# A change to a kernel

A Trainium2 kernel in raw Bass. Each change is traced through the code before it is run; then its result is given, and at the end why.

## The reference

~~~python
import numpy as np
import jax
import jax.numpy as jnp
def _softmax(x, axis=-1):
    return jax.nn.softmax(x, axis=axis)
def _gelu(x):
    return jax.nn.gelu(x, approximate=True)
def _silu(x):
    return jax.nn.silu(x)
def _sigmoid(x):
    return jax.nn.sigmoid(x)
def _layernorm(x, axis=-1, eps=1e-05):
    m = jnp.mean(x, axis=axis, keepdims=True)
    v = jnp.var(x, axis=axis, keepdims=True)
    return (x - m) / jnp.sqrt(v + eps)
def _scatter_add(tgt, idx, src, axis=0):
    return tgt.at[idx].add(src)
def _segment_sum(src, seg, n):
    return jax.ops.segment_sum(src, seg, n)
kernel_name = 'mk_adj_resnorm_d1_adj_r2_5ab0a3'
def setup_inputs(seed: int=0):
    np.random.seed(seed)
    _w = jnp.asarray
    def _rec_inputs():
        import jax
        import jax.numpy as jnp
        _gk = jax.random.key(seed)
        x = -0.0002928 + 1 * jax.random.normal(jax.random.fold_in(_gk, 1), (8192, 256), jnp.float32)
        _a = jax.random.bernoulli(jax.random.fold_in(_gk, 2), 0.00195312, (8192, 8192))
        _a = jnp.logical_or(_a, jnp.swapaxes(_a, -1, -2))
        _a = jnp.logical_or(_a, jnp.eye(8192, dtype=bool))
        _af = _a.astype(jnp.float32)
        _af = _af * jax.random.uniform(jax.random.fold_in(_gk, 3), (8192, 8192), jnp.float32, 0.05, 1)
        adj = _af
        return (x, adj)
    x, adj = _rec_inputs()
    def _L0_gnn_setup():
        import jax, jax.numpy as jnp
        import numpy as np
        EPS = 1e-08
        key = jax.random.key(seed)
        k1, k2, k3, k4 = jax.random.split(key, 4)
        N, IN, OUT = (4096, 256, 256)
        x = jax.random.normal(k1, (N, IN), dtype=jnp.float32)
        adj = jax.random.uniform(k2, (N, N), dtype=jnp.float32)
        W = jax.random.normal(k3, (OUT, IN), dtype=jnp.float32) * (1.0 / np.sqrt(IN))
        b = jax.random.normal(k4, (OUT,), dtype=jnp.float32) * 0.01
        return {'x': x, 'adj': adj, 'W': W, 'b': b}
    _L0_gnn_all = _L0_gnn_setup()
    _L0_gnn_in = {k: v for k, v in _L0_gnn_all.items() if k in ('W', 'b')}
    del _L0_gnn_all
    return {'x': x, 'adj': adj, 'L0_gnn_W': _L0_gnn_in['W'], 'L0_gnn_b': _L0_gnn_in['b']}
def reference(x, adj, L0_gnn_W, L0_gnn_b):
    import jax
    import jax.numpy as jnp
    def _L0_gnn_ref(x, adj, W, b):
        import jax, jax.numpy as jnp
        import numpy as np
        EPS = 1e-08
        deg = adj.sum(axis=1)
        dis = (deg + EPS) ** (-0.5)
        a_norm = dis[:, None] * adj * dis[None, :]
        h = a_norm @ x
        return h @ W.T + b
    x = _layernorm(x + _L0_gnn_ref(x, adj, L0_gnn_W, L0_gnn_b), axis=-1)
    return x
_drawn_inputs = setup_inputs
def setup_inputs(seed=0):
    import zlib
    import numpy as np
    out = dict(_drawn_inputs(seed))
    spreads = {}
    factors = {'L0_gnn_b': 6.272}
    for name, (base, spread) in spreads.items():
        noise = np.random.default_rng([zlib.crc32(name.encode()), seed]).standard_normal(out[name].shape)
        drawn = base * np.exp(spread * noise) if base else spread * noise
        out[name] = jnp.asarray(drawn.astype(out[name].dtype))
    for name, factor in factors.items():
        out[name] = (out[name] * factor).astype(out[name].dtype)
    return out
~~~

## The kernel

This version passes the check below. Lines that stand in the diff are not repeated here, as marked.

~~~python
import concourse.bass as bass
from concourse import mybir
from concourse.alu_op_type import AluOpType as ALU
from contextlib import ExitStack
F32 = mybir.dt.float32
F32R = mybir.dt.float32r
ACT = mybir.ActivationFunctionType
AX_X = mybir.AxisListType.X
P = 128
N = 8192
D = 256
Q = 32
PANELS = N // P
TILES = 8
CHUNKS = PANELS // TILES
GROUPS = CHUNKS
CW = TILES * P
QUARTERS = 4
QW = N // QUARTERS
QT = QW // P
ROWGROUPS = P // Q
RING = 3
DEG_EPS = 1e-8
# ... lines 24 to 42 stand in the diff
    ctx = ExitStack()
    with ctx:
        def sb(name, shape, dt=F32):
            return ctx.enter_context(nc.sbuf_tensor(name, shape, dt))
        def sem(name):
            return ctx.enter_context(nc.semaphore(name))
        raw = sb("raw", [P, QUARTERS, QW])
        tr = sb("tr", [P, 2, CW])
        hi = sb("hi", [P, RING, CW], F32R)
        lo = sb("lo", [P, RING, CW], F32R)
        y = sb("y", [P, PANELS, 2 * D], F32R)
        wt_sb = sb("wt_sb", [P, 2, D])
        xt_sb = sb("xt_sb", [P, 2, P])
        bias_sb = sb("bias_sb", [P, D])
        same_row = sb("same_row", [P, Q])
        minus_half = sb("minus_half", [P, 1])
        ones = sb("ones", [P, 1])
        sums = sb("sums", [P, 2, QUARTERS, ROWGROUPS])
        row_sum = sb("row_sum", [P, ROWGROUPS])
        spread = sb("spread", [P, ROWGROUPS, Q])
# ... lines 63 to 70 stand in the diff
        var_eps = sb("var_eps", [P, 1])
        rstd = sb("rstd", [P, 1])
        prod = ctx.enter_context(nc.psum_tensor("prod", [P, 2, 2 * D], F32))
        y_ps = ctx.enter_context(nc.psum_tensor("y_ps", [P, 2 * D], F32))
# ... lines 75 to 81 stand in the diff
        consts_made = sem("consts_made")
        summed = [sem(f"summed{k}") for k in range(QUARTERS)]
        transposed = sem("transposed")
        hi_done = sem("hi_done")
        lo_done = sem("lo_done")
        chunk_used = sem("chunk_used")
        row_sum_done = sem("row_sum_done")
        spread_done = sem("spread_done")
        fold_done = sem("fold_done")
        deg_done = sem("deg_done")
        dis_done = sem("dis_done")
        y_ps_done = sem("y_ps_done")
        y_hi_done = sem("y_hi_done")
        y_done = sem("y_done")
        half_read = sem("half_read")
        prod_read = sem("prod_read")
        spill_out = sem("spill_out")
        res_done = sem("res_done")
        z_done = sem("z_done")
        stats_done = sem("stats_done")
        mean_var_done = sem("mean_var_done")
# ... lines 103 to 124 stand in the diff
                sp.dma_start(raw[:, k, :], adj_rows[p, k, :, :]).then_inc(rows_in[k], 16)
            def wait_quarter_used(g, p, q, k):
                wait_apart(sp, summed[k], p + 1)
                if g > 2 * k:
                    wait_apart(sp, transposed, rows_base(g) + q * g + min(g, 2 * k + 2))
            for k in range(QUARTERS):
                load_quarter(0, k)
            for g in range(GROUPS):
                last = g == GROUPS - 1
                with sp.Fori(0, TILES - 1 if last else TILES) as q:
                    p = g * TILES + q
# ... lines 136 to 155 stand in the diff
            pool.dma_start(bias_sb[:, :], bias).then_inc(const_in, 16)
            pool.dma_start(xt_sb[:, :, :], x_t[0, :, :, :]).then_inc(xt_in, 16)
            pool.memset(minus_half[:, :], -0.5).then_inc(consts_made, 1)
            pool.memset(ones[:, :], 1.0).then_inc(consts_made, 1)
            pool.memset(same_row[:, :], 0.0).then_inc(consts_made, 1)
            for a in range(ROWGROUPS):
                pool.wait_ge(consts_made, 3 + a)
                pool.affine_select(out=same_row[:, :], in_=same_row[:, :], compare_op=ALU.not_equal, fill=1.0,
                                   base=-Q * a, pattern=[[-1, Q]], channel_multiplier=1).then_inc(consts_made, 1)
            def powers(p):
                wait_apart(pool, deg_done, p + 1)
                pool.tensor_tensor(dis[:, bass.ds(p, 1)], deg_col[:, :], minus_half[:, :], ALU.pow)\
                    .then_inc(dis_done, 1)
            def store_partial(p):
                pool.wait_ge(prod_read, p - TILES + 1)
                pool.dma_start(partial[p, :, :], spill[:, :]).then_inc(spill_out, 16)
            def load_xt(p):
                pool.wait_ge(y_ps_done, p)
                pool.dma_start(xt_sb[:, :, :], x_t[p, :, :, :]).then_inc(xt_in, 16)
            with pool.Fori(1, TILES + 1) as p:
                powers(p - 1)
                load_xt(p)
            with pool.Fori(TILES + 1, PANELS) as p:
                powers(p - 1)
                load_xt(p)
# ... lines 181 to 230 stand in the diff
            def y_high(p):
                act.wait_ge(dis_done, p + 1)
                act.wait_ge(y_ps_done, p + 1)
                act.activation(y[:, p, 0:D], y_ps[:, 0:D], ACT.Copy, scale=dis[:, bass.ds(p, 1)])\
# ... lines 235 to 268 stand in the diff
            def transpose(g, n0, c):
                split = n0 + c - 1 if c >= 2 else n0
                if not isinstance(split, int) or split > 0:
                    dve.wait_ge(lo_done, split)
                k, h = c // 2, c % 2 * TILES
                blocks = raw[:, k, :].rearrange("p (r t c) -> p t r c", r=ROWGROUPS, c=Q)[:, h:h + TILES]
                dve.transpose(tr[:, c % 2, :].rearrange("p (t r c) -> p t r c", t=TILES, c=Q), blocks)\
                    .then_inc(transposed, 1)
            def low_part(src, n, slot):
# ... lines 278 to 286 stand in the diff
                dve.tensor_reduce(row_sum[:, :], sums[:, p % 2, :, :].rearrange("p k r -> p r k"), AX_X, ALU.add)\
                    .then_inc(row_sum_done, 1)
                dve.wait_ge(row_sum_done, p + 1)
                if not isinstance(p, int) or p > 0:
                    dve.wait_ge(fold_done, p)
                dve.tensor_tensor(spread[:, :, :], same_row[:, None, :].to_broadcast([P, ROWGROUPS, Q]),
                                  row_sum[:, :, None].to_broadcast([P, ROWGROUPS, Q]), ALU.mult)\
                    .then_inc(spread_done, 1)
            def degrees(p):
                dve.wait_ge(fold_done, p + 1)
                if not isinstance(p, int) or p > 0:
                    dve.wait_ge(dis_done, p)
                dve.tensor_scalar(deg_col[:, :], deg_ps[:, 0:1], DEG_EPS, None, ALU.add).then_inc(deg_done, 1)
            def y_low(p):
                dve.wait_ge(y_hi_done, p + 1)
                dve.scalar_tensor_tensor(out=y[:, p, D:2 * D], in0=y_ps[:, 0:D], scalar=dis[:, bass.ds(p, 1)],
                                         in1=y[:, p, 0:D].bitcast(F32), op0=ALU.mult, op1=ALU.subtract)\
                    .then_inc(y_done, 1)
            def save_partial(p, chunks):
                m = p - TILES
                dve.wait_ge(chunk_used, chunks)
                if not isinstance(m, int) or m > 0:
                    dve.wait_ge(spill_out, 16 * m)
                dve.tensor_copy(spill[:, :], prod[:, p % 2, D:2 * D]).then_inc(half_read, 1)
                dve.wait_ge(half_read, m + 1)
# ... lines 312 to 395 stand in the diff
                pe.wait_ge(spread_done, p + 1)
                if not isinstance(p, int) or p > 0:
                    pe.wait_ge(deg_done, p)
                pe.matmul(deg_ps[:, 0:1], spread[:, :, :].rearrange("p r c -> p (r c)"), ones[:, :],
                          start=True, stop=True).then_inc(fold_done, 1)
            def x_w(p):
                pe.wait_ge(xt_in, 16 * (p + 1))
                if not isinstance(p, int) or p > 0:
                    pe.wait_ge(y_done, p)
                for h in range(2):
                    ins = pe.matmul(y_ps[:, 0:D], xt_sb[:, h, :], wt_sb[:, h, :], start=h == 0, stop=h == 1)
                ins.then_inc(y_ps_done, 1)
            def multiply(bank, n, slot, c, first, last):
                pe.wait_ge(lo_done, n + 1)
                for t in range(TILES):
                    tile = c * TILES + t
                    cols = slice(t * P, (t + 1) * P)
                    def by_high(stop):
                        return pe.matmul(prod[:, bank, :], hi[:, slot, cols], y[:, tile, :],
                                         start=first and t == 0, stop=stop)
                    def by_low():
                        return pe.matmul(prod[:, bank, D:2 * D], lo[:, slot, cols], y[:, tile, 0:D],
                                         start=False, stop=False)
                    if t < TILES - 1:
                        by_high(False)
                        by_low()
                    else:
                        by_low()
# ... lines 424 to 465 stand in the diff
    from concourse import mybir as _mybir
    from concourse.bass_utils import run_bass_kernel_spmd as _run
    x, adj, w, b = (_np.asarray(a) for a in (x, adj, L0_gnn_W, L0_gnn_b))
    arrays = {
        "adj_rows": _np.ascontiguousarray(
            adj.reshape(PANELS, ROWGROUPS, Q, QUARTERS, QT, ROWGROUPS, Q).transpose(0, 3, 5, 2, 1, 4, 6)
        ).reshape(PANELS, QUARTERS, P, QW),
        "adj_cols": _np.ascontiguousarray(
            adj.reshape(PANELS, P, CHUNKS, TILES, P).transpose(0, 2, 4, 3, 1)
        ).reshape(PANELS, CHUNKS, P, CW),
        "x": _np.ascontiguousarray(x),
        "x_t": _np.ascontiguousarray(x.reshape(PANELS, P, 2, P).transpose(0, 3, 2, 1)),
        "w_t": _np.ascontiguousarray(w.reshape(D, 2, P).transpose(2, 1, 0)),
        "bias": _np.ascontiguousarray(_np.broadcast_to(b, (P, D))),
    }
    nc = _bacc.Bacc("TRN2", target_bir_lowering=False, num_devices=1)
    f32 = _mybir.dt.float32
    ins = {k: nc.dram_tensor(k, a.shape, f32, kind="ExternalInput").ap() for k, a in arrays.items()}
    out = nc.dram_tensor("out", (N, D), f32, kind="ExternalOutput").ap()
    partial = nc.dram_tensor("partial", (PANELS, P, D), f32).ap()
    gnn_kernel(nc, out=out, partial=partial, **ins)
    r = _run(nc, [arrays], core_ids=[0])
    return r.results[0]["out"]
~~~

## The check

Each version is built for the chip and then run in the instruction-level simulator with its race detector on. The run must end, and the outputs must be finite and agree with the reference within bounds. A version can fail by a data race, a semaphore race, a deadlock, NaN or inf, wrong values, a read of memory that it has not written, or a refusal by the build. The simulator fills memory that was never written with NaN and refuses most reads of bytes that still belong to an earlier tile.

## Change 1, to the kernel above

~~~diff
--- before.py
+++ after.py
@@ -24,19 +24,28 @@
 NORM_EPS = 1e-5
 FIRST_CHUNKS = TILES * sum(range(GROUPS))
 FIRST_PANELS = PANELS - TILES
-LOOKBACK = 8
-def dve_sums(g):
-    return (0, 2) if g <= 2 else (0,)
+TURN = CHUNKS + 1
+FOLD_AFTER = 0
+SPREAD_AFTER, SAVE_AFTER, DEGREES_AFTER, Y_AFTER = 0, 1, 3, 5
 def rows_base(g):
     return TILES * sum(range(g))
-def cols_unroll(g):
-    return {4: 2, 5: 2, 6: 4, 7: 8}.get(g, 1)
 def cols_base(g):
-    return FIRST_CHUNKS + TILES * sum(CHUNKS - k for k in range(g))
-def back(t, turn):
-    same = [s for s in range(turn) if s % RING == t % RING]
-    earlier = [s for s in same if s < t]
-    return min(RING, t - earlier[-1] if earlier else t + turn - same[-1])
+    return FIRST_CHUNKS + TILES * TURN * g
+def ring_slot(t, period):
+    return 1 if period > 1 and period % RING == 1 and t == period - 1 else t % RING
+def ring_distances():
+    periods = [("rows", g, g) for g in range(1, GROUPS)] + [("cols", g, TURN) for g in range(GROUPS // 2)]
+    used, n, found = {}, 0, {}
+    for sweep, g, period in periods:
+        least = [RING] * period
+        for _ in range(TILES):
+            for t in range(period):
+                slot = ring_slot(t, period)
+                least[t] = min(least[t], n - used.get(slot, -RING))
+                used[slot] = n
+                n += 1
+        found[sweep, g] = least
+    return found
 def gnn_kernel(nc, adj_rows, adj_cols, x, x_t, w_t, bias, out, partial):
     x_panels = x.rearrange("(n p) d -> n p d", p=P)
     out_panels = out.rearrange("(n p) d -> n p d", p=P)
@@ -63,8 +72,9 @@
         deg_col = sb("deg_col", [P, 1])
         dis = sb("dis", [P, PANELS])
         spill = sb("spill", [P, D])
-        res = sb("res", [P, 2, D])
-        part = sb("part", [P, 2, D])
+        raw_more = sb("raw_more", [P, CW])
+        res = tr[:, 0, :].rearrange("p (i j d) -> p i j d", i=2, j=2)
+        part = tr[:, 1, :].rearrange("p (i j d) -> p i j d", i=2, j=2)
         z = sb("z", [P, 2, D])
         stats = sb("stats", [P, 6])
         mean_var = sb("mean_var", [P, 2])
@@ -75,7 +85,7 @@
         deg_ps = ctx.enter_context(nc.psum_tensor("deg_ps", [P, 2 * D], F32))
         unused = ctx.enter_context(nc.psum_tensor("unused", [P, ROWGROUPS, QW // ROWGROUPS], F32))
         rows_in = [sem(f"rows_in{k}") for k in range(QUARTERS)]
-        cols_in = [sem(f"cols_in{k}") for k in range(LOOKBACK)]
+        cols_in = [sem(f"cols_in{k}") for k in range(TURN)]
         const_in = sem("const_in")
         xt_in = sem("xt_in")
         res_in = sem("res_in")
@@ -103,22 +113,21 @@
         var_done = sem("var_done")
         rstd_done = sem("rstd_done")
         out_done = sem("out_done")
-        out_stored = sem("out_stored")
+        out_stored = [sem(f"out_stored{j}") for j in range(2)]
         block = ctx.enter_context(nc.Block())
         def wait_apart(eng, semaphore, count):
             eng.compute_val(count)
             eng.wait_ge(consts_made, 3 + ROWGROUPS)
             eng.wait_ge(semaphore, count)
         def raw_chunk(slot):
-            return raw[:, slot // 2, slot % 2 * CW:(slot % 2 + 1) * CW]
-        def cols_slot(g, t):
-            turns = [(TILES // cols_unroll(k), cols_unroll(k) * (CHUNKS - k)) for k in range(g)]
-            slot = (sum(chunks for _, chunks in turns) + t) % LOOKBACK
-            loads = start = 0
-            for n, chunks in turns:
-                loads += n * sum((start + s) % LOOKBACK == slot for s in range(chunks))
-                start += chunks
-            return slot, loads
+            return raw[:, slot // 2, slot % 2 * CW:(slot % 2 + 1) * CW] if slot < CHUNKS else raw_more[:, :]
+        distances = ring_distances()
+        def turn_chunk(g, t):
+            return (0, g + t) if t < CHUNKS - g else (1, t - 1)
+        def turn_panels(g, i):
+            return g * TILES + i, (GROUPS - 1 - g) * TILES + i
+        def res_loads(g, i):
+            return (3 * TILES if g > 0 else 0) + max(g - 1, 0) * 4 * TILES + (4 if g > 0 else 3) * (i + 1)
         @block.sync
         def _(sp):
             def load_quarter(p, k):
@@ -136,20 +145,37 @@
                     for k in range(QUARTERS):
                         wait_quarter_used(g, p, q, k)
                         load_quarter(p + 1, k)
-            def load_chunk(p, c, slot):
-                sp.dma_start(raw_chunk(slot), adj_cols[p, c, :, :]).then_inc(cols_in[slot], 16)
-            for c in range(CHUNKS):
-                if c % 2 == 0:
-                    wait_quarter_used(GROUPS - 1, PANELS - 1, TILES - 1, c // 2)
-                load_chunk(0, c, cols_slot(0, c)[0])
-            for g in range(GROUPS):
-                unroll, per_panel = cols_unroll(g), CHUNKS - g
-                turn = unroll * per_panel
-                with sp.Fori(1 if g == 0 else 0, TILES // unroll) as i:
-                    for t in range(turn):
-                        wait_apart(sp, lo_done, cols_base(g) + i * turn + t + 1 - turn)
-                        load_chunk(g * TILES + i * unroll + t // per_panel, g + t % per_panel,
-                                   cols_slot(g, t)[0])
+            def load_chunk(g, i, t):
+                j, c = turn_chunk(g, t)
+                sp.dma_start(raw_chunk(t), adj_cols[turn_panels(g, i)[j], c, :, :]).then_inc(cols_in[t], 16)
+            def load_res(g, i):
+                turn = g * TILES + i
+                if not isinstance(turn, int) or turn > 0:
+                    wait_apart(sp, res_in, 16 * res_loads(g, i - 1))
+                if not isinstance(turn, int) or turn > 1:
+                    wait_apart(sp, z_done, 2 * turn - 2)
+                for j, p in enumerate(turn_panels(g, i)):
+                    sp.dma_start(res[:, i % 2, j, :], x_panels[p, :, :]).then_inc(res_in, 16)
+                    if g > 0 or j > 0:
+                        sp.dma_start(part[:, i % 2, j, :], partial[p, :, :]).then_inc(res_in, 16)
+            load_chunk(0, 0, TURN - 1)
+            for t in range(CHUNKS):
+                if t % 2 == 0:
+                    wait_quarter_used(GROUPS - 1, PANELS - 1, TILES - 1, t // 2)
+                load_chunk(0, 0, t)
+            sp.wait_ge(lo_done, FIRST_CHUNKS)
+            sp.wait_ge(spill_out, 16 * FIRST_PANELS)
+            load_res(0, 0)
+            def load_turn(g, i):
+                for t in range(TURN):
+                    wait_apart(sp, lo_done, cols_base(g) + (i - 1) * TURN + t + 1)
+                    load_chunk(g, i, t)
+                    if t == 2:
+                        load_res(g, i)
+            load_turn(0, 1)
+            for g in range(GROUPS // 2):
+                with sp.Fori(2 if g == 0 else 0, TILES) as i:
+                    load_turn(g, i)
         @block.gpsimd
         def _(pool):
             pool.dma_start(wt_sb[:, :, :], w_t).then_inc(const_in, 16)
@@ -181,50 +207,38 @@
                 store_partial(p - 1)
             powers(PANELS - 1)
             store_partial(PANELS - 1)
-            pool.wait_ge(spill_out, 16 * FIRST_PANELS)
-            def load_res(p, with_partial):
-                pool.dma_start(res[:, p % 2, :], x_panels[p, :, :]).then_inc(res_in, 16)
-                pool.dma_start(part[:, p % 2, :], partial[p if with_partial else TILES, :, :])\
-                    .then_inc(res_in, 16)
-            def add_bias(p):
-                wait_apart(pool, res_in, 32 * (p + 1))
-                pool.tensor_tensor(res[:, p % 2, :], res[:, p % 2, :], bias_sb[:, :], ALU.add)\
-                    .then_inc(res_done, 1)
-            def finish(p):
-                pool.wait_ge(var_done, p + 1)
-                pool.tensor_tensor(rstd[:, :], var_eps[:, :], minus_half[:, :], ALU.pow).then_inc(rstd_done, 1)
-                pool.wait_ge(out_done, p + 1)
-                pool.dma_start(out_panels[p, :, :], z[:, p % 2, :]).then_inc(out_stored, 16)
-            load_res(0, False)
-            add_bias(0)
-            load_res(1, False)
-            add_bias(1)
-            with pool.Fori(0, TILES - 2) as p:
-                finish(p)
-                load_res(p + 2, False)
-                add_bias(p + 2)
-            with pool.Fori(TILES - 2, PANELS - 2) as p:
-                finish(p)
-                load_res(p + 2, True)
-                add_bias(p + 2)
-            finish(PANELS - 2)
-            finish(PANELS - 1)
-            pool.wait_ge(out_stored, 16 * PANELS)
+            def add_bias(g, i):
+                wait_apart(pool, res_in, 16 * res_loads(g, i))
+                for j in range(2):
+                    pool.tensor_tensor(res[:, i % 2, j, :], res[:, i % 2, j, :], bias_sb[:, :], ALU.add)\
+                        .then_inc(res_done, 1)
+            def finish(g, i):
+                for j, p in enumerate(turn_panels(g, i)):
+                    done = 2 * (g * TILES + i) + j + 1
+                    pool.wait_ge(var_done, done)
+                    pool.tensor_tensor(rstd[:, :], var_eps[:, :], minus_half[:, :], ALU.pow).then_inc(rstd_done, 1)
+                    pool.wait_ge(out_done, done)
+                    pool.dma_start(out_panels[p, :, :], z[:, j, :]).then_inc(out_stored[j], 16)
+            for g in range(GROUPS // 2):
+                with pool.Fori(0, TILES) as i:
+                    add_bias(g, i)
+                    finish(g, i)
+            for j in range(2):
+                pool.wait_ge(out_stored[j], 16 * PANELS // 2)
         @block.scalar
         def _(act):
-            def sum_quarter(g, p, k):
+            def sum_quarter(p, k):
                 act.wait_ge(rows_in[k], 16 * (p + 1))
-                before = [j for j in range(k) if j not in dve_sums(g)]
-                if before:
-                    act.wait_ge(summed[before[-1]], p + 1)
+                if k > 0:
+                    act.wait_ge(summed[k - 1], p + 1)
                 elif not isinstance(p, int) or p > 0:
                     act.wait_ge(summed[QUARTERS - 1], p)
                 for r in range(ROWGROUPS):
                     ins = act.activation(unused[:, r, :], raw[:, k, r * QW // ROWGROUPS:(r + 1) * QW // ROWGROUPS],
                                          ACT.Copy, accum_out=sums[:, p % 2, k, r:r + 1])
                 ins.then_inc(summed[k], 1)
-            def high_part(src, n, slot, t, turn):
-                used = n - back(t, turn) + 1
+            def high_part(src, n, slot, distance):
+                used = n - distance + 1
                 if not isinstance(used, int) or used > 0:
                     act.wait_ge(chunk_used, used)
                 act.activation(hi[:, slot, :], src, ACT.Copy).then_inc(hi_done, 1)
@@ -235,34 +249,28 @@
                     .then_inc(y_hi_done, 1)
             def rows_panel(g, q):
                 p, n0 = g * TILES + q, rows_base(g) + q * g
+                if not isinstance(p, int) or p > 1:
+                    act.wait_ge(row_sum_done, p - 1)
                 for k in range(QUARTERS):
-                    if k not in dve_sums(g):
-                        if not isinstance(p, int) or p > 1:
-                            act.wait_ge(row_sum_done, p - 1)
-                        sum_quarter(g, p, k)
+                    sum_quarter(p, k)
                     for c in range(2 * k, min(g, 2 * k + 2)):
                         act.wait_ge(transposed, n0 + c + 1)
-                        high_part(tr[:, c % 2, :], n0 + c, (ring_start + c) % RING, c, g)
-                    if k == 1 and (not isinstance(p, int) or p > 0):
+                        high_part(tr[:, c % 2, :], n0 + c, ring_slot(c, g), distances["rows", g][c])
+                    if k == 2 and (not isinstance(p, int) or p > 0):
                         y_high(p - 1)
-            ring_start = 0
             for g in range(GROUPS):
                 peeled = {0: 2, 1: 1}.get(g, 0)
                 for q in range(peeled):
                     rows_panel(g, q)
                 with act.Fori(peeled, TILES) as q:
                     rows_panel(g, q)
-                ring_start = (ring_start + g) % RING
             y_high(PANELS - 1)
-            for g in range(GROUPS):
-                unroll, per_panel = cols_unroll(g), CHUNKS - g
-                turn = unroll * per_panel
-                with act.Fori(0, TILES // unroll) as i:
-                    for t in range(turn):
-                        slot, loads = cols_slot(g, t)
-                        act.wait_ge(cols_in[slot], 16 * (loads + i + 1))
-                        high_part(raw_chunk(slot), cols_base(g) + i * turn + t, (ring_start + t) % RING, t, turn)
-                ring_start = (ring_start + turn) % RING
+            for g in range(GROUPS // 2):
+                with act.Fori(0, TILES) as i:
+                    for t in range(TURN):
+                        act.wait_ge(cols_in[t], 16 * (g * TILES + i + 1))
+                        high_part(raw_chunk(t), cols_base(g) + i * TURN + t, ring_slot(t, TURN),
+                                  distances["cols", g][t])
         @block.vector
         def _(dve):
             dve.wait_ge(consts_made, 3 + ROWGROUPS)
@@ -278,9 +286,6 @@
                 dve.wait_ge(hi_done, n + 1)
                 dve.tensor_tensor(lo[:, slot, :], src, hi[:, slot, :].bitcast(F32), ALU.subtract)\
                     .then_inc(lo_done, 1)
-            def sum_quarter(p, k):
-                dve.tensor_reduce(sums[:, p % 2, k, :], raw[:, k, :].rearrange("p (r c) -> p r c", r=ROWGROUPS),
-                                  AX_X, ALU.add).then_inc(summed[k], 1)
             def spread_sums(p):
                 for k in range(QUARTERS):
                     dve.wait_ge(summed[k], p + 1)
@@ -312,84 +317,85 @@
                 dve.tensor_tensor(spill[:, :], prod[:, p % 2, 0:D], spill[:, :], ALU.add).then_inc(prod_read, 1)
             def rows_panel(g, q, with_last, with_partial):
                 p, n0 = g * TILES + q, rows_base(g) + q * g
-                if with_last:
-                    spread_sums(p - 1)
-                for k in range(QUARTERS):
-                    dve.wait_ge(rows_in[k], 16 * (p + 1))
-                    for c in range(2 * k, min(g, 2 * k + 2)):
-                        transpose(g, n0, c)
-                        if c >= 1:
-                            low_part(tr[:, (c - 1) % 2, :], n0 + c - 1, (ring_start + c - 1) % RING)
-                    if k in dve_sums(g):
-                        sum_quarter(p, k)
-                    if k == 0 and with_last:
+                def next_transpose(c):
+                    if c % 2 == 0:
+                        dve.wait_ge(rows_in[c // 2], 16 * (p + 1))
+                    transpose(g, n0, c)
+                if g > 0:
+                    next_transpose(0)
+                for c in range(max(g, 1)):
+                    last = c >= g - 1
+                    if c + 1 < g:
+                        next_transpose(c + 1)
+                    if g > 0:
+                        low_part(tr[:, c % 2, :], n0 + c, ring_slot(c, g))
+                    if with_last and c == SPREAD_AFTER:
+                        spread_sums(p - 1)
+                    if with_partial and (c == SAVE_AFTER or last and c < SAVE_AFTER):
+                        save_partial(p - 1, n0)
+                    if with_last and (c == DEGREES_AFTER or last and c < DEGREES_AFTER):
                         degrees(p - 1)
-                if g > 0:
-                    low_part(tr[:, (g - 1) % 2, :], n0 + g - 1, (ring_start + g - 1) % RING)
-                if with_last:
-                    y_low(p - 1)
-                if with_partial:
-                    save_partial(p - 1, n0)
-            ring_start = 0
+                    if with_last and (c == Y_AFTER or last and c < Y_AFTER):
+                        y_low(p - 1)
             for g in range(GROUPS):
                 peeled = 2 if g <= 1 else 0
                 for q in range(peeled):
                     rows_panel(g, q, with_last=g + q > 0, with_partial=g * q > 0)
                 with dve.Fori(peeled, TILES) as q:
                     rows_panel(g, q, with_last=True, with_partial=g > 0)
-                ring_start = (ring_start + g) % RING
             spread_sums(PANELS - 1)
             degrees(PANELS - 1)
             y_low(PANELS - 1)
             save_partial(PANELS - 1, FIRST_CHUNKS)
-            def add_up(p, with_partial, chunks):
-                m = FIRST_PANELS + p
-                s = p % 2
+            def add_up(g, i, j):
+                p, seq = turn_panels(g, i)[j], 2 * (g * TILES + i) + j
+                m = FIRST_PANELS + seq
+                chunks = cols_base(g) + i * TURN + (CHUNKS - g if j == 0 else TURN)
+                ours = part[:, i % 2, j, :]
                 dve.wait_ge(chunk_used, chunks)
-                dve.wait_ge(res_done, p + 1)
-                if not isinstance(p, int) or p > 1:
-                    dve.wait_ge(out_stored, 16 * (p - 1))
-                if with_partial:
-                    dve.tensor_tensor(part[:, s, :], prod[:, s, D:2 * D], part[:, s, :], ALU.add)\
-                        .then_inc(half_read, 1)
+                dve.wait_ge(res_done, seq + 1)
+                if g > 0 or not isinstance(i, int) or i > 0:
+                    dve.wait_ge(out_stored[j], 16 * (g * TILES + i))
+                if g > 0 or j > 0:
+                    dve.tensor_tensor(ours, prod[:, j, D:2 * D], ours, ALU.add).then_inc(half_read, 1)
                 else:
-                    dve.tensor_copy(part[:, s, :], prod[:, s, D:2 * D]).then_inc(half_read, 1)
+                    dve.tensor_copy(ours, prod[:, j, D:2 * D]).then_inc(half_read, 1)
                 dve.wait_ge(half_read, m + 1)
-                dve.tensor_tensor(part[:, s, :], prod[:, s, 0:D], part[:, s, :], ALU.add).then_inc(prod_read, 1)
+                dve.tensor_tensor(ours, prod[:, j, 0:D], ours, ALU.add).then_inc(prod_read, 1)
                 dve.wait_ge(prod_read, m + 1)
-                dve.scalar_tensor_tensor(out=z[:, s, :], in0=part[:, s, :], scalar=dis[:, bass.ds(p, 1)],
-                                         in1=res[:, s, :], op0=ALU.mult, op1=ALU.add).then_inc(z_done, 1)
-                wait_apart(dve, z_done, p + 1)
-                dve.bn_stats(stats[:, :], z[:, s, :]).then_inc(stats_done, 1)
-                wait_apart(dve, stats_done, p + 1)
+                dve.scalar_tensor_tensor(out=z[:, j, :], in0=ours, scalar=dis[:, bass.ds(p, 1)],
+                                         in1=res[:, i % 2, j, :], op0=ALU.mult, op1=ALU.add).then_inc(z_done, 1)
+                wait_apart(dve, z_done, seq + 1)
+                dve.bn_stats(stats[:, :], z[:, j, :]).then_inc(stats_done, 1)
+                wait_apart(dve, stats_done, seq + 1)
                 dve.bn_aggr(mean_var[:, :], stats[:, :]).then_inc(mean_var_done, 1)
-                dve.wait_ge(mean_var_done, p + 1)
+                dve.wait_ge(mean_var_done, seq + 1)
                 dve.tensor_scalar(var_eps[:, :], mean_var[:, 1:2], NORM_EPS, None, ALU.add).then_inc(var_done, 1)
-            def normalise(p):
-                dve.wait_ge(rstd_done, p + 1)
-                s = p % 2
-                dve.tensor_scalar(z[:, s, :], z[:, s, :], mean_var[:, 0:1], rstd[:, :], ALU.subtract, ALU.mult)\
+            def normalise(g, i, j):
+                dve.wait_ge(rstd_done, 2 * (g * TILES + i) + j + 1)
+                dve.tensor_scalar(z[:, j, :], z[:, j, :], mean_var[:, 0:1], rstd[:, :], ALU.subtract, ALU.mult)\
                     .then_inc(out_done, 1)
-            def cols_turn(g, i, last):
-                unroll, per_panel = cols_unroll(g), CHUNKS - g
-                turn = unroll * per_panel
-                for t in range(turn):
-                    p, c = g * TILES + i * unroll + t // per_panel, t % per_panel
-                    low_part(raw_chunk(cols_slot(g, t)[0]), cols_base(g) + i * turn + t, (ring_start + t) % RING)
-                    there_is, with_partial = last if t < per_panel else (True, g > 0)
-                    if there_is and c == min(1, per_panel - 1):
-                        add_up(p - 1, with_partial, cols_base(g) + i * turn + t - c)
-                    if there_is and c == per_panel - 1:
-                        normalise(p - 1)
-            for g in range(GROUPS):
-                peeled = {0: 3, 1: 1}.get(g, 0)
-                for i in range(peeled):
-                    cols_turn(g, i, (g + i > 0, False))
-                with dve.Fori(peeled, TILES // cols_unroll(g)) as i:
-                    cols_turn(g, i, (True, g > 0))
-                ring_start = (ring_start + cols_unroll(g) * (CHUNKS - g)) % RING
-            add_up(PANELS - 1, True, cols_base(GROUPS))
-            normalise(PANELS - 1)
+            def cols_turn(g, i, with_last):
+                for t in range(TURN):
+                    low_part(raw_chunk(t), cols_base(g) + i * TURN + t, ring_slot(t, TURN))
+                    for j in range(2):
+                        end = CHUNKS - g if j == 0 else TURN
+                        for place, step in ((end + 1, add_up), (end + 2, normalise)):
+                            if place == t:
+                                step(g, i, j)
+                            elif place - TURN == t and with_last:
+                                step(g, i - 1, j)
+            for g in range(GROUPS // 2):
+                cols_turn(g, 0, False)
+                if g == 0:
+                    cols_turn(0, 1, True)
+                with dve.Fori(2 if g == 0 else 1, TILES) as i:
+                    cols_turn(g, i, True)
+                for j in range(2):
+                    end = CHUNKS - g if j == 0 else TURN
+                    for place, step in ((end + 1, add_up), (end + 2, normalise)):
+                        if place >= TURN:
+                            step(g, TILES - 1, j)
         @block.tensor
         def _(pe):
             def fold_sums(p):
@@ -424,42 +430,38 @@
                         by_high(last).then_inc(chunk_used, 1)
             def rows_panel(g, q, with_last):
                 p, n0 = g * TILES + q, rows_base(g) + q * g
-                if with_last:
+                m = p - TILES
+                if with_last and g <= 1:
                     fold_sums(p - 1)
                     x_w(p - 1)
-                if g == 0:
-                    return
-                m = p - TILES
-                if not isinstance(m, int) or m > 1:
+                if g > 0 and (not isinstance(m, int) or m > 1):
                     pe.wait_ge(prod_read, m - 1)
                 for c in range(g):
                     if c == g - 1:
                         pe.wait_ge(y_done, TILES * g)
-                    multiply(p % 2, n0 + c, (ring_start + c) % RING, c, c == 0, c == g - 1)
+                    multiply(p % 2, n0 + c, ring_slot(c, g), c, c == 0, c == g - 1)
+                    if g > 1 and c == FOLD_AFTER:
+                        fold_sums(p - 1)
+                        x_w(p - 1)
             pe.wait_ge(const_in, 32)
-            ring_start = 0
             for g in range(GROUPS):
                 peeled = 2 if g <= 1 else 0
                 for q in range(peeled):
                     rows_panel(g, q, with_last=g + q > 0)
                 with pe.Fori(peeled, TILES) as q:
                     rows_panel(g, q, with_last=True)
-                ring_start = (ring_start + g) % RING
             fold_sums(PANELS - 1)
             x_w(PANELS - 1)
-            for g in range(GROUPS):
-                unroll, per_panel = cols_unroll(g), CHUNKS - g
-                turn = unroll * per_panel
-                with pe.Fori(0, TILES // unroll) as i:
-                    for t in range(turn):
-                        p, c = g * TILES + i * unroll + t // per_panel, g + t % per_panel
-                        if c == g:
-                            pe.wait_ge(prod_read, FIRST_PANELS + p - 1)
+            for g in range(GROUPS // 2):
+                with pe.Fori(0, TILES) as i:
+                    for t in range(TURN):
+                        j, c = turn_chunk(g, t)
+                        if t in (0, CHUNKS - g):
+                            pe.wait_ge(prod_read, FIRST_PANELS + 2 * (g * TILES + i) + j - 1)
                         if c == CHUNKS - 1:
                             pe.wait_ge(y_done, PANELS)
-                        multiply(p % 2, cols_base(g) + i * turn + t, (ring_start + t) % RING, c,
-                                 c == g, c == CHUNKS - 1)
-                ring_start = (ring_start + turn) % RING
+                        multiply(j, cols_base(g) + i * TURN + t, ring_slot(t, TURN), c,
+                                 t in (0, CHUNKS - g), c == CHUNKS - 1)
 def kernel(x, adj, L0_gnn_W, L0_gnn_b):
     import numpy as _np
     import concourse.bacc as _bacc
~~~

### Trace

1. Hunks in order.
- Constants: `TURN` = 9, `FOLD_AFTER`, the `*_AFTER` places, `ring_slot`, `ring_distances`; `cols_base(g)` = 224 + 72g.
- SBUF: `res` and `part` become views of `tr`; `raw_more` is new.
- Semaphores: nine `cols_in`, two `out_stored`.
- SP: column loads go by turns of 9 chunks, and SP also loads `res`/`part`.
- Pool: `add_bias`, `finish` per turn.
- ACT: sums all quarters, `y_high` moves to k == 2, ring slots are static.
- DVE: row work is interleaved by c; `add_up`/`normalise` are placed by t.
- PE: `fold_sums`/`x_w` after chunk 0 for g > 1; columns use bank j.

2. Space. `res` and `part` were 2*256*4 = 2048 B each, 4096 together; `raw_more` is 1024*4 = 4096. Growth is nil. The view `(i j d)` has 2*2*256 = 1024 = CW elements. Closed.

3. Coverage. `turn_chunk(0, t)`: t 0..7 gives chunks 0..7 of panel i, t = 8 gives chunk 7 of panel 56+i. g = 3: t 0..4 gives chunks 3..7 of panel 24+i; t 5..8 gives chunks 4..7 of panel 32+i. The row phase supplied c < group, so the two complement each other. `start` falls at t = 0 and 8-g, `stop` at c = 7. Each bank j is its own 2 KiB, so one group's start clears no bit of the other.

4. Ring. Could a slot be overwritten early? Period 4 gives 0,1,2,1 and period 7 gives 0,1,2,0,1,2,1. `least` takes the minimum over eight trips and runs through group changes. g = 2, t = 0 follows slot 0 of g = 1 at distance 1, so every g = 2 panel waits for the chunk just before. PE finishes that one with no need of the new hi, so this is only slower. g = 1 has distance 1: n = 0 gives used = 0 in the peeled trip, and later trips wait for n. DVE overwrites `lo` only after `hi_done`, which ACT raises after that `chunk_used` wait. Closed.

5. `tr` in rows. `next_transpose(c + 1)` precedes `low_part(c)`. For c+1 = 2 the split is n0+1: chunk 0's lo, the last use of `tr[:, 0]`. For c+1 = 1 the split is n0, all of the previous panel. ACT's read precedes lo through `hi_done`. Closed by `dve.wait_ge(lo_done, split)`.

6. Row-phase cycles. g = 7, panel p:
- DVE does lo(0) and `spread_sums(p-1)`, whose `fold_done` wait concerns the panel before.
- PE does chunk 0, then `fold_sums` and `x_w`.
- At c = 1 `save_partial(p-1, n0)` needs only panel p-1's matmuls and p-2's store.
- At c = 3 `degrees` finds the fold done.
- At c = 5 `y_low` needs `y_high`, which ACT issues after hi(5), before quarter 3.
- In panel 56 PE waits for `y_done` 56 only at c = 6.

For g = 4, `y_low` follows lo(3); hi(3), in slot 1, needs chunk 1 used, and PE can reach chunk 2 before its `y_done` 32 wait. For g = 1, PE folds first, and in panel 8 DVE runs lo, spread, degrees, y_low before PE needs `y_done` 8. For g = 0, `range(max(g, 1))` gives one trip and `last` is true. No cycle.

7. Removed waits. DVE no longer waits on `rows_in` for unused quarters, but then it does not read them. All four `summed[k]` now come from ACT, chained k-1 to k and quarter 3 to the next panel, which orders writes to `unused`. `row_sum_done >= p-1` stands once before all writes to `sums[:, p % 2]`. SP's refill still waits on `summed[k]` and `transposed`. Closed.

8. Overlay of `tr`. Can a DMA land under a late transpose? SP waits for `lo_done` 224 before `load_res(0, 0)`; the last lo follows the last hi and transpose. `spill_out` 16*56 = 896 precedes reads of `partial`. Closed.

9. Raw buffers. Turn 0 waits per quarter for the last row users. `raw_more` has no earlier user. Turn i chunk t waits for `lo_done` base+(i-1)*9+t+1, exactly its last reader. At g = 1, i = 0 this is 296-9+t+1, the final turn of g = 0. `cols_in[t]` has one load outstanding and is waited at 16*(8g+i+1). Closed.

10. `res_in`. g = 0 loads 3 per turn: totals 3..24; g = 1 starts at 24, ends 56; g = 2 starts at 24+32 = 56. `load_res` waits for the previous total, so 16 * total cannot be filled by a later DMA, the hazard of shared DMA semaphores that the Trainium skill describes (DMA: Bandwidth & Descriptors). Overwriting slot i%2 waits for `z_done` 2*turn-2: turn 2 waits 2, both z of turn 0; turn 8 waits 14, both of turn 6. `add_bias` waits for the whole turn's loads, so `res_done` also covers `part`. Closed.

11. Column order on DVE. g = 0: add_up(0) at next t = 0, normalise(0) then add_up(1) at t = 1, normalise(1) at t = 2. g = 3: j = 0 at t = 6, 7; j = 1 at next t = 1, 2. Each normalise precedes the next add_up, so `var_eps` is rewritten only after `rstd_done`. `mean_var`: normalise reads it, and bn_aggr, later on DVE, rewrites it. Between them the z op's completion is waited on. The DVE page has the next op start after the pipe empties unless not held; that page's strict FIFO queue and the waits on later operations put the read earlier. The tail after each Fori runs places >= 9 in seq order and i = 0 uses `with_last=False`: nothing is doubled or skipped. Seq ends at 63.

12. Banks. Bank 0, turn 0 waits for `prod_read` 55: panel 62, also bank 0. Bank 1 waits for 56: panel 63. Turn 5 waits for 65 (seq 8) and 66 (seq 9). DVE reads j = 0 after `chunk_used` base+9i+8-g, while PE is on bank 1, and j = 1 after base+9i+9. PE's t = 0 at g = 0 needs add_up of the last turn's j = 0, which DVE runs after lo(0); lo(0) does not need PE's current chunk. No collision, no cycle.

13. Pool and SP cycles. `add_bias(i+1)` follows `finish(i)`, which needs out_done at DVE t = 2 of turn i+1; the earliest add_up of turn i+1 is t = 6. SP's `z_done` wait at turn i, t = 2 needs add_up at DVE turn i-1, t = 1, before the `lo_done` it already met. z[:, j] is rewritten after `out_stored[j]` 16*turn, so one store per semaphore is in flight; the final wait is 16*32 = 512 each. Closed.

14. Names. `LOOKBACK`, `back`, `cols_slot`, `ring_start` and `dve_sums` have no printed use left. Dynamic `i % 2` indexing of a rearranged view is ordinary indexing of an access pattern. Register demand of SP's 9 to 11 computed counts per body cannot be told from the text.

15. Weighing. No fault was found. The riskiest new access is SP's DMA into `res`/`part` laid over `tr`; `sp.wait_ge(lo_done, FIRST_CHUNKS)` closes it at the start and `wait_apart(sp, z_done, 2 * turn - 2)` afterwards. The forecast is a pass, with residual doubt about the same-engine reuse of `mean_var` and builder limits.

Verdict before the run: it passes the check (chance of passing: 86 in 100).

### Result

The version passed the check.

## Why change 1 passed

A near version failed with a semaphore race:

~~~text
SemaphoreRace: DVE (I-6841) waits for semaphore $143 out_stored >= 16, which can be met by Pool (I-1206) (incremented it to 16) and also by Pool (I-1218) (incremented it to 32): on hardware the wait may pass after either.
~~~

From that version to this one:

~~~diff
--- before.py
+++ after.py
@@ -114,5 +114,5 @@
         rstd_done = sem("rstd_done")
         out_done = sem("out_done")
-        out_stored = sem("out_stored")
+        out_stored = [sem(f"out_stored{j}") for j in range(2)]
         block = ctx.enter_context(nc.Block())
         def wait_apart(eng, semaphore, count):
@@ -219,10 +219,11 @@
                     pool.tensor_tensor(rstd[:, :], var_eps[:, :], minus_half[:, :], ALU.pow).then_inc(rstd_done, 1)
                     pool.wait_ge(out_done, done)
-                    pool.dma_start(out_panels[p, :, :], z[:, j, :]).then_inc(out_stored, 16)
+                    pool.dma_start(out_panels[p, :, :], z[:, j, :]).then_inc(out_stored[j], 16)
             for g in range(GROUPS // 2):
                 with pool.Fori(0, TILES) as i:
                     add_bias(g, i)
                     finish(g, i)
-            pool.wait_ge(out_stored, 16 * PANELS)
+            for j in range(2):
+                pool.wait_ge(out_stored[j], 16 * PANELS // 2)
         @block.scalar
         def _(act):
@@ -355,5 +356,5 @@
                 dve.wait_ge(res_done, seq + 1)
                 if g > 0 or not isinstance(i, int) or i > 0:
-                    dve.wait_ge(out_stored, 16 * (seq - 1))
+                    dve.wait_ge(out_stored[j], 16 * (g * TILES + i))
                 if g > 0 or j > 0:
                     dve.tensor_tensor(ours, prod[:, j, D:2 * D], ours, ALU.add).then_inc(half_read, 1)
~~~

Two output stores can be in flight together. In group 0, `normalise(0)` falls at t = 1 of the next turn and `normalise(1)` at t = 2; Pool starts each store once `out_done` allows. `add_up` for seq 2 comes only at t = 0 of the turn after, so both stores may be outstanding when DVE is about to overwrite `z[:, 0, :]`.

The near version counted both on one semaphore. Its wait `16 * (seq - 1)` is 16 at seq 2, and the message says that Pool (I-1206) or Pool (I-1218) could meet it. Those are likely the stores of seq 0 and seq 1, in that order. If the second met it, the first could still be reading `z[:, 0, :]`.

This version gives each z buffer its own semaphore: `then_inc(out_stored[j], 16)`, paired with `dve.wait_ge(out_stored[j], 16 * (g * TILES + i))`. At seq 2 the wait is for 16 on `out_stored[0]`. Its next increment belongs to the store of seq 2, which needs `out_done` 3 and so follows this very wait.

The deciding rule stands in the message and in the Trainium skill (DMA: Bandwidth & Descriptors): two DMAs in flight whose increments are not ordered must not share a semaphore whose partial count is waited on. A chip run of either version was not run.

The trace in hindsight. The forecast was right. Step 13 decided it: "one store per semaphore is in flight; the final wait is 16*32 = 512 each" closes exactly the fault of the near version. Step 11 credits the strict FIFO queue to the DVE page; the PSUM and TensorE pages state it. The recounts agree: `res_in` totals 24 and 56, `prod_read` waits 55, 56, 65 and 66, `cols_base(1)` 296. Step 15 ranked the overlay on `tr` as riskier than the z stores, though the overlay's waits hold too. Step 14 left register demand open; the build now settles it for this kernel. The same-engine reuse of `mean_var` drew no report from the simulator, which does not settle the chip.

To carry over. When one turn starts several DMA stores and a later wait asks for only the first of them, check that no other store that can be in flight increments the same semaphore, unless its increment is ordered after the first's; here one semaphore per z buffer does that.
